# A change to a kernel

A Trainium2 kernel in raw Bass. Each change is traced through the code before it is run; then its result is given, and at the end why.

## The inputs

From the reference program:

~~~python
kernel_name = 'mk_vit_tower_cls_d4_tok_img1024_r4_820176'
~~~

The reference program's inputs, by name, type and shape:

~~~text
x: float32 [32, 3, 128, 128]
cls_tok: float32 [1, 1, 256]
L0_tok_W: float32 [256, 768]
L0_tok_b: float32 [256]
L0_attn_w_qkv: float32 [3072, 256]
L0_attn_w_proj: float32 [256, 1024]
L0_attn_b_proj: float32 [256]
L0_ffn_w1: float32 [256, 1024]
L0_ffn_b1: float32 [1024]
L0_ffn_w2: float32 [1024, 256]
L0_ffn_b2: float32 [256]
L1_attn_ln_gamma: float32 [256]
L1_attn_ln_beta: float32 [256]
L1_attn_w_qkv: float32 [3072, 256]
L1_attn_w_out: float32 [256, 1024]
L1_attn_b_out: float32 [256]
L1_ffn_Wg: float32 [256, 8]
L1_ffn_W1: float32 [8, 256, 512]
L1_ffn_W2: float32 [8, 256, 512]
L1_ffn_W3: float32 [8, 512, 256]
L2_attn_w_disp: float32 [256, 256]
L2_attn_b_disp: float32 [256]
L2_attn_w_val: float32 [256, 256]
L2_attn_b_val: float32 [256]
L2_attn_rel_pos_emb: float32 [32, 16]
L2_attn_w_state: float32 [16, 16]
L2_attn_b_state: float32 [16]
L2_attn_w_strain: float32 [16, 16]
L2_attn_b_strain: float32 [16]
L2_attn_w_state_i: float32 [16, 16]
L2_attn_w_state_j: float32 [16, 16]
L2_attn_w_pos: float32 [16, 16]
L2_attn_w_bond_out: float32 [16, 1]
L2_attn_b_bond_out: float32 [1]
L2_attn_w_damage: float32 [16, 16]
L2_attn_b_damage: float32 [16]
L2_attn_w_damage_out: float32 [16, 1]
L2_attn_b_damage_out: float32 [1]
L2_attn_w_cproj: float32 [256, 256]
L2_attn_b_cproj: float32 [256]
L2_ffn_wg: float32 [256, 16]
L2_ffn_bg: float32 [16]
L2_ffn_w1: float32 [16, 256, 64]
L2_ffn_b1: float32 [16, 64]
L2_ffn_w2: float32 [16, 64, 256]
L2_ffn_b2: float32 [16, 256]
L2_ffn_gamma: float32 [256]
L2_ffn_beta: float32 [256]
L3_attn_W_attn: float32 [256, 768]
L3_attn_b_attn: float32 [768]
L3_attn_W_proj: float32 [256, 256]
L3_attn_b_proj: float32 [256]
L3_ffn_Wg: float32 [256, 8]
L3_ffn_bg: float32 [8]
L3_ffn_W1: float32 [8, 256, 256]
L3_ffn_b1: float32 [8, 256]
L3_ffn_W2: float32 [8, 256, 256]
L3_ffn_b2: float32 [8, 256]
~~~

## The kernel

This version passes the check below. Parts that the changes do not touch are left out, as marked.

~~~python
import concourse.bass as bass
from concourse import mybir
from contextlib import ExitStack
f32 = mybir.dt.float32
bf16 = mybir.dt.bfloat16
ACT = mybir.ActivationFunctionType
ALU = mybir.AluOpType
AX = mybir.AxisListType
B, NPATCH, S, D = 32, 64, 65, 256
T = B * S
KC = D // 128
GS = 4
GT = GS * S
NG = B // GS
FT = 416
NF = T // FT
# ... lines 17 to 35 left out
    return ap.rearrange("p a b -> p (a b)")
def steps(nc, k, st, n):
    g = st.enter_context(nc.Fori(0, n))
# ... lines 39 to 53 stand in the diff
            @block.sync
            def _(sp):
                loads(sp)
        @block.tensor
        def _(pe):
            def mean(t):
                if t >= 2:
                    pe.wait_ge(k.centred, t - 1)
                for c in range(KC):
                    mm = nc.tensor.matmul(sums[t % 2][:, 0:FT], k.MEAN[:, :], src[:, c, cols[t]],
# ... lines 64 to 121 stand in the diff
        P = st.enter_context(nc.sbuf_tensor("patches", [128, 6, B * NPATCH], f32))
        WT = st.enter_context(nc.sbuf_tensor("tok_w", [128, 6, D], f32))
        block = st.enter_context(nc.Block())
# ... lines 125 to 127 left out
        def _(sp):
# ... lines 129 to 134 left out
            for dst, src in k.small_loads:
                sp.dma_start(dst, src).then_inc(k.small, 16)
# ... lines 137 to 139 left out
        def _(pool):
            nc.gpsimd.memset(k.MEAN[:, :], 1.0 / D).then_inc(k.consts, 1)
            nc.gpsimd.memset(k.ONES[:, :], 1.0).then_inc(k.consts, 1)
# ... lines 143 to 159 left out
        def _(act):
            act.wait_ge(k.tok_w, 48)
            for g in range(NG):
                for m in range(KC):
                    n = g * KC + m
                    act.wait_ge(k.filled, n + 1)
                    nc.scalar.activation(Hs[:, m, g * GS:(g + 1) * GS, 1:S],
                                         k.ps[n % 4][:, 0:G].rearrange("p (b s) -> p b s", s=NPATCH),
# ... lines 168 to 180 stand in the diff
    if r < 8:
        return half, (r // 4) * 8 + 4 * half + r % 4, None
    return half, None, r - 8
# ... lines 184 to 199 left out
def attention_fixed_point(nc, k):
    W = 2 * GT
    wsem, wcount = k.attn_loaded[0]
    with ExitStack() as st:
        def sb(name, shape, dt=f32):
            return st.enter_context(nc.sbuf_tensor(name, shape, dt))
        X = [sb("a0_x", [128, KC, GT]), sb("a0_x_next", [128, KC, GT])]
        QK = sb("a0_qk", [128, 16, GT])
        V = sb("a0_v", [S, GS, INNER])
# ... lines 209 to 240 left out
        def move(dve, i, t):
            _, n, w = qkv_place(QK, V, t)
            dve.wait_ge(k.signed, i + 1)
            nc.vector.scalar_tensor_tensor(C[0:n, i % 4, 0:w], SG[0:n, i % 4, 0:w], -HALF, C[0:n, i % 4, 0:w],
                                           ALU.mult, ALU.add).then_inc(k.moved, 1)
        def rounds(dve, i, t):
            dst, n, w = qkv_place(QK, V, t)
            dve.wait_ge(k.moved, i + 1)
            nc.vector.tensor_scalar(dst, C[0:n, i % 4, 0:w], MAGIC, -MAGIC, ALU.add, ALU.add).then_inc(k.rounded, 1)
# ... lines 250 to 280 left out
        def step(g, block, more):
# ... lines 282 to 348 left out
            def _(act):
                for u in range(NU + 3):
# ... lines 351 to 364 left out
                    if 1 <= u <= NU:
                        v = u - 1
                        act.wait_ge(k.summed, v + 1)
                        if v >= 1:
                            act.wait_ge(k.inverted, v)
                        nc.scalar.activation(LD[:, :].rearrange("p (r c) -> p r c", r=2), Sc[v % 2][0:S, :, 0:GT],
                                             ACT.Ln).then_inc(k.logged, 1)
                    if u < NU:
                        act.wait_ge(k.score_done, u + 1)
                        if u >= 2:
                            act.wait_ge(k.multiplied, u - 1)
                            act.wait_ge(k.summed, u - 1)
                        nc.scalar.activation(E[:, u % 2], SC[:, u % 2], ACT.Exp, scale=1.0 / QK8).then_inc(k.exped, 1)
                    if 1 <= u <= NU:
                        act.wait_ge(k.logged, v + 1)
                        if v >= 2:
                            act.wait_ge(k.multiplied, v - 1)
                        nc.scalar.activation(RD[:, v % 2], LD[:, :], ACT.Exp, scale=-1.0).then_inc(k.inverted, 1)
# ... lines 383 to 390 left out
            def _(dve):
# ... lines 392 to 399 left out
                for u in range(NU + 3):
# ... lines 401 to 414 left out
                    if 2 <= u <= NU + 1:
                        v = u - 2
                        pr = PR[:, v % 2]
                        dve.wait_ge(k.inverted, v + 1)
                        if v >= 2:
                            dve.wait_ge(k.weighted, v - 1)
                        nc.vector.tensor_tensor(pr, E[:, v % 2], RD[:, v % 2], ALU.mult).then_inc(k.multiplied, 1)
# ... lines 422 to 426 left out
                    if 2 <= u <= NU + 1:
                        dve.wait_ge(k.multiplied, v + 1)
# ... lines 429 to 436 left out
                    if u >= 3:
# ... lines 438 to 440 left out
                        nc.vector.scalar_tensor_tensor(CO[:, :], SO[:, :], -HALF, CO[:, :], ALU.mult,
# ... lines 442 to 449 left out
                for m in range(KC):
# ... lines 451 to 454 left out
                    nc.vector.scalar_tensor_tensor(C[:, m, 0:GT], SG[:, m, 0:GT], -HALF, C[:, m, 0:GT], ALU.mult,
# ... lines 456 to 466 left out
def ffn_piecewise(nc, k):
    NH = 8
    wsem, wcount = k.ffn0_loaded
    with ExitStack() as st:
        def sb(name, shape):
            return st.enter_context(nc.sbuf_tensor(name, shape, f32))
        SH = sb("f0_shifted", [128, 2, FT])
        XQ = sb("f0_rounded", [128, 2, FT])
        XS = sb("f0_left", [128, 2, FT])
# ... lines 476 to 480 left out
        g, block = steps(nc, k, st, NF)
# ... lines 482 to 500 left out
        def _(act):
            for m in range(NH):
                act.wait_ge(k.floored, m + 1)
# ... lines 504 to 506 left out
                nc.scalar.activation(Y0[:, m % 2], XS[:, m % 2], ACT.Gelu).then_inc(k.gelu0, 1)
                nc.scalar.activation(Y1[:, m % 2], XS[:, m % 2], ACT.Gelu, bias=k.EPS[:, 1:2]).then_inc(k.gelu1, 1)
# ... lines 509 to 514 stand in the diff
                    pool.wait_ge(k.multiplied, m - 1)
                nc.gpsimd.tensor_tensor(DY[:, m % 2], Y1[:, m % 2], Y0[:, m % 2], ALU.subtract).then_inc(k.subtracted, 1)
        @block.vector
        def _(dve):
            def segment(m):
# ... lines 520 to 523 left out
                                        ALU.add).then_inc(k.evicted, 1)
                dve.wait_ge(k.evicted, m + 1)
                nc.vector.tensor_scalar(XQ[:, m % 2], SH[:, m % 2], -FMAGIC, None, ALU.add).then_inc(k.quantised, 1)
# ... lines 527 to 535 stand in the diff
                nc.vector.scalar_tensor_tensor(DY[:, m % 2], XQ[:, m % 2], 4.0, DY[:, m % 2], ALU.mult,
                                               ALU.mult).then_inc(k.multiplied, 1)
                dve.wait_ge(k.multiplied, m + 1)
# ... lines 539 to 553 left out
def attention_softmax(nc, k):
    W = 2 * GT
    wsem, wcount = k.attn_loaded[1]
    with ExitStack() as st:
        def sb(name, shape, dt=f32):
            return st.enter_context(nc.sbuf_tensor(name, shape, dt))
        X = [sb("a1_x", [128, KC, GT]), sb("a1_x_next", [128, KC, GT])]
        QK = sb("a1_qk", [128, 16, GT])
        V = sb("a1_v", [S, GS, INNER])
# ... lines 563 to 574 left out
        def evict(act, i, t):
            dst, n, w = qkv_place(QK, V, t)
            act.wait_ge(k.filled, i + 1)
            nc.scalar.activation(dst, lin[i % 3][0:n, 0:w], ACT.Copy).then_inc(k.evicted, 1)
# ... lines 579 to 594 left out
        def step(g, block, more):
            Hg = k.H[:, :, bass.ds(g * GT, GT)]
            slots = SLOT_TILES if more else SLOT_TILES[:5] + [range(0)] * 6
# ... lines 598 to 603 left out
            def _(pe):
# ... lines 605 to 611 left out
                for u in range(NU + 3):
                    todo = list(slots[u])
                    if u < NU:
# ... lines 615 to 617 left out
                        if u >= 2:
                            pe.wait_ge(k.copied, u - 1)
# ... lines 620 to 636 left out
                    if 2 <= u <= NU + 1:
                        v = u - 2
                        h, s = v // GS, v % GS
                        pe.wait_ge(k.copied, v + 1)
# ... lines 641 to 653 left out
                pe.wait_ge(k.copied, NU)
# ... lines 655 to 663 left out
            def _(act):
# ... lines 665 to 671 left out
                for u in range(NU + 3):
                    todo = list(slots[u])
                    if u >= 3:
# ... lines 675 to 677 left out
                        nc.scalar.activation(OT[:, 4 * h:4 * h + 4, s * S:(s + 1) * S],
                                             PV[:, 0:GT].rearrange("p (j c) -> p j c", j=4), ACT.Copy).then_inc(k.out_done, 1)
# ... lines 680 to 683 left out
                    if 1 <= u <= NU:
# ... lines 685 to 688 left out
                        nc.scalar.activation(PT[:, v % 2].rearrange("p (r c) -> p r c", r=2), Sc[v % 2][0:S, :, 0:GT],
                                             ACT.Copy).then_inc(k.copied, 1)
                    qkv(todo[1:])
            @block.vector
            def _(dve):
                nc.vector.tensor_copy(X[0][:, :, :], k.XN[:, :, bass.ds(g * GT, GT)]).then_inc(k.xg, 1)
                for u in range(NU + 1):
                    if u < NU:
# ... lines 697 to 707 left out
                        nc.vector.tensor_tensor(sm, sm, MX[:, u % 2].unsqueeze(2).to_broadcast([S, 8, S]),
                                                ALU.subtract).then_inc(k.centred, 1)
# ... lines 710 to 712 left out
                        nc.vector.reciprocal(SUM[:, u % 2], SUM[:, u % 2]).then_inc(k.inverted, 1)
                        dve.wait_ge(k.inverted, u + 1)
                        nc.vector.tensor_tensor(sm, sm, SUM[:, u % 2].unsqueeze(2).to_broadcast([S, 8, S]),
                                                ALU.mult).then_inc(k.probs, 1)
# ... lines 717 to 726 left out
def gates(nc, k, kind, E, WG, bias, store):
# ... lines 728 to 730 left out
    with ExitStack() as st:
        def sb(name, shape):
            return st.enter_context(nc.sbuf_tensor(f"{name}_{k.gates}", shape, f32))
# ... lines 734 to 750 left out
        def _(pe):
            pe.wait_ge(k.gate_w, 16 * k.gate_loads)
# ... lines 753 to 770 left out
        def _(dve):
# ... lines 772 to 794 left out
            if kind == "top2":
# ... lines 796 to 798 left out
                nc.vector.tensor_tensor(M2[:, :], M2[:, :], M1[:, :], ALU.subtract).then_inc(k.centred, 1)
# ... lines 800 to 806 left out
            else:
                link(nc.vector.reduce_max(M1[:, :], L[:, :, :], AX.X))
                nc.vector.tensor_tensor(L[:, :, :], L[:, :, :], per_expert(M1[:, :]), ALU.subtract).then_inc(k.centred, 1)
# ... lines 810 to 862 left out
def experts(nc, k, kind, E, store, weights, WIDTH, NF1):
# ... lines 864 to 866 left out
    with ExitStack() as st:
        def sb(name, shape):
            return st.enter_context(nc.sbuf_tensor(f"{name}_{k.mixtures}", shape, f32))
# ... lines 870 to 948 left out
        def _(dve):
            for n in range(2 * NF + 1):
                if PAIR and n < 2 * NF:
                    if n >= 2:
                        dve.wait_ge(k.projected, n - 1)
                    for q in range(NF1):
                        j = n * NF1 + q
                        dve.wait_ge(k.signed, j + 1)
                        nc.vector.tensor_tensor(HID[:, n % 2, q, :], SU[:, j % 2], k.ps[2 * (j % 3) + 1][:, 0:FT],
                                                ALU.mult).then_inc(k.hidden, 1)
                if n >= 1:
# ... lines 960 to 967 left out
                    for m in range(KC):
                        if PAIR:
                            nc.vector.tensor_tensor(TY[:, m], k.ps[6 + m][:, 0:FT], gate, ALU.mult).then_inc(k.gated, 1)
                        else:
                            b = 4 * D + KC + m
                            nc.vector.scalar_tensor_tensor(TY[:, m], k.ps[6 + m][:, 0:FT], W[x][:, b:b + 1], gate,
                                                           ALU.add, ALU.mult).then_inc(k.gated, 1)
# ... lines 975 to 978 left out
def windows(nc, k, skewed):
# ... lines 980 to 983 left out
    with ExitStack() as st:
        def sb(name, shape, dt=f32):
            return st.enter_context(nc.sbuf_tensor(name, shape, dt))
# ... lines 987 to 1001 left out
        def cols(bank):
# ... lines 1003 to 1005 left out
        def front_load(act, g):
            nc.scalar.activation(XG[:, :, :], k.XN[:, :, bass.ds(g * GT, GT)], ACT.Copy).then_inc(k.xg, 1)
# ... lines 1008 to 1014 left out
        def state_product(pe):
            pe.wait_ge(k.centred, 1)
            for m in range(KC):
                nc.tensor.matmul(cols(k.ps[m]), STATE, rows(MD, m), start=True, stop=True).then_inc(k.filled, 1)
        def inner_products(pe, m):
# ... lines 1020 to 1026 left out
            nc.tensor.matmul(cols(bank[0]), WJ, rows(ST, m), start=False, stop=True).then_inc(k.filled, 1)
            nc.tensor.matmul(cols(bank[1]), NSTRAIN, disp, start=True, stop=False)
            nc.tensor.matmul(cols(bank[1]), WI, rows(ST, m), start=False, stop=True).then_inc(k.filled, 1)
            if m == 1:
                pe.wait_ge(k.evicted, 2 * KC + 4)
            nc.tensor.matmul(cols(bank[2]), WDAM, disp, start=True, stop=True).then_inc(k.filled, 1)
# ... lines 1033 to 1037 left out
        def evict_state(act):
            for m in range(KC):
                act.wait_ge(k.filled, KC + m + 1)
                nc.scalar.activation(rows(ST, m), cols(k.ps[m]), ACT.Identity, bias=k.A2B[:, 2:3]).then_inc(k.evicted, 1)
        def evict_inner(act, g, m):
# ... lines 1043 to 1045 left out
            nc.scalar.activation(rows(AS, m), cols(bank[0]), ACT.Identity).then_inc(k.evicted, 1)
            act.wait_ge(k.filled, 2 * KC + 3 * m + 2)
            nc.scalar.activation(rows(BS, m), cols(bank[1]), ACT.Identity, bias=k.A2B[:, 3:4]).then_inc(k.evicted, 1)
            act.wait_ge(k.filled, 2 * KC + 3 * m + 3)
            nc.scalar.activation(rows(AD, m), cols(bank[2]), ACT.Identity).then_inc(k.evicted, 1)
            nc.scalar.activation(rows(BD, m), cols(bank[2]), ACT.Identity, scale=-1.0, bias=k.A2B[:, 4:5]).then_inc(k.evicted, 1)
        def window_stage(dve, n):
# ... lines 1053 to 1062 left out
            elif n == 5:
                nc.vector.tensor_tensor(MD[:, :, :], src[:, :, LAGS - 1:PAD],
                                        k.INVC[:, :].unsqueeze(1).to_broadcast([128, R, S]), ALU.mult).then_inc(k.moved, 1)
            else:
                nc.vector.tensor_tensor(MD[:, :, :], MD[:, :, :], DP[:, :, LAGS - 1:PAD], ALU.subtract).then_inc(k.centred, 1)
# ... lines 1068 to 1076 left out
        def centre(dve, s):
# ... lines 1078 to 1085 left out
            nc.vector.tensor_tensor(WS[:, s], WS[:, s], MX[:, s].unsqueeze(1).to_broadcast([S, LAGS, HEADS]),
                                    ALU.subtract).then_inc(k.shifted, 1)
# ... lines 1088 to 1090 left out
        def normaliser(dve, g):
# ... lines 1092 to 1095 left out
            nc.vector.reciprocal(total, total).then_inc(k.inverted, 1)
# ... lines 1097 to 1126 left out
        with ExitStack() as loop:
# ... lines 1128 to 1141 left out
            def _(pe):
# ... lines 1143 to 1149 left out
                for j in range(LAGS // 4):
# ... lines 1151 to 1158 left out
                    for m in range(KC):
                        for kind in range(2):
                            for q in range(4):
                                lag, slot = LAG[4 * j + q], (4 * j + q) % SLOTS
                                rows32 = slice(32 * (3 - q), 32 * (4 - q))
                                mm = nc.tensor.matmul(cols(k.ps[4 * half + 2 * kind + m])[rows32, :, lag:S],
# ... lines 1165 to 1179 left out
            def sigmoid(act, half):
                for m in range(KC):
                    n = half * KC + m
                    act.wait_ge(k.bonded, 4 * half + 4)
                    if n >= 1:
                        act.wait_ge(k.multiplied, n)
# ... lines 1186 to 1188 left out
            def _(act):
                for n, lag in enumerate(LAG):
                    inner = U[:, n % SLOTS].rearrange("p a r s -> p (a r) s")[:, :, 0:S - lag]
                    act.wait_ge(k.added, n + 1)
                    if n % 4 == 3:
                        act.wait_ge(k.offset, n // 4 + 1)
# ... lines 1195 to 1210 left out
            def _(dve):
                def combine(half):
                    if half == 0:
                        dve.wait_ge(k.transposed, GS)
                    for m in range(KC):
# ... lines 1216 to 1219 left out
                        nc.vector.scalar_tensor_tensor(lg, SIG[:, :], -10.0, k.ps[4 * half + m][:, 0:GT], ALU.mult,
                                                       ALU.add).then_inc(k.multiplied, 1)
                        dve.wait_ge(k.multiplied, n + 1)
                        nc.vector.tensor_scalar(lg, lg, k.A2B[:, 6:7], None, ALU.add).then_inc(k.combined, 1)
                AS, BS, AD, BD = (of_group(ap, g) for ap in (ASs, BSs, ADs, BDs))
                for n, lag in enumerate(LAG):
                    w = S - lag
                    if n >= SLOTS:
                        dve.wait_ge(k.bonded, n // 4 - 2)
                    nc.vector.scalar_tensor_tensor(U[:, n % SLOTS, 0, :, 0:w], AS[:, :, 0:w], k.POS[:, lag:lag + 1],
                                                   BS[:, :, lag:S], ALU.add, ALU.add).then_inc(k.added, 1)
# ... lines 1231 to 1243 stand in the diff
            def _(sp):
                sp.wait_ge(k.zeroed, 16 * NG)
                store(sp, before)
# ... lines 1247 to 1266 left out
        mm = nc.tensor.matmul(out[r:r + 32, :], V32[:, s, 8 * c + h, :], PT[:, h * S:(h + 1) * S],
                              start=(h % 2 == 0), stop=(h % 2 == 1))
    return mm
def windows_out(nc, k, skewed):
# ... lines 1271 to 1273 left out
    with ExitStack() as st:
        def sb(name, shape, dt=f32):
            return st.enter_context(nc.sbuf_tensor(name, shape, dt))
# ... lines 1277 to 1301 left out
        def _(pe):
# ... lines 1303 to 1310 left out
            for n in range(NB + 1):
                if n < NB:
                    s, c = n // 2, n % 2
                    if c == 0:
                        pe.wait_ge(k.multiplied, s + 1)
                    if n >= 2:
                        pe.wait_ge(k.copied, n - 1)
# ... lines 1318 to 1322 left out
                if n >= 1:
                    v = n - 1
                    s, c = v // 2, v % 2
                    pe.wait_ge(k.copied, v + 1)
# ... lines 1327 to 1338 left out
        def _(act):
            for n in range(NB):
# ... lines 1341 to 1343 left out
                nc.scalar.activation(PT[:, n % 2].rearrange("p (r c) -> p r c", r=2), Tr[n % 2][0:S, :, 0:GT],
                                     ACT.Copy).then_inc(k.copied, 1)
        @block.vector
        def _(dve):
            def pairs(ap):
                return ap.rearrange("p (a e w) -> p a e w", e=2, w=DH3)
            def normalise(s):
                wd = WD[:, s, :].rearrange("p (c h) -> p c h", h=HEADS)
                dve.wait_ge(k.arrived[s], 16)
                nc.vector.tensor_tensor(wd, wd, k.RSUM[:, bass.ds(g * GS + s, 1), :].to_broadcast([S, S, HEADS]),
                                        ALU.mult).then_inc(k.multiplied, 1)
# ... lines 1355 to 1371 left out
def small_tables(nc, k):
    with nc.Block() as block:
# ... lines 1374 to 1378 left out
        def _(act):
            act.wait_ge(k.a2_w, 16 * k.a2_loads)
            act.wait_ge(k.filled, 1)
            nc.scalar.activation(k.POS[:, :], k.ps[0][:, 0:LAGS], ACT.Copy).then_inc(k.evicted, 1)
            nc.scalar.mul(k.A2W["nstrain"], k.A2W["strain"], -1.0).then_inc(k.evicted, 1)
# ... lines 1384 to 1392 stand in the diff
    with ExitStack() as st:
        def sb(name, shape, dt=f32):
            return st.enter_context(nc.sbuf_tensor(name, shape, dt))
# ... lines 1396 to 1406 left out
                nc.vector.tensor_copy(SELB[:, :], SEL[:, :]).then_inc(k.selected, 1)
        g, block = steps(nc, k, st, NF)
# ... lines 1409 to 1415 stand in the diff
                    pe.wait_ge(k.hidden, m - 2)
                for c in range(KC):
                    nc.tensor.matmul(k.ps[m % 3][:, 0:FT], k.F2W1[:, c, m * 128:(m + 1) * 128], k.XN[:, c, cols],
                                     start=(c == 0), stop=(c == KC - 1))
                nc.tensor.matmul(k.ps[3 + m % 3][:, 0:FT], k.EXB[:, m * 128:(m + 1) * 128], SELB[:, cols],
                                 start=True, stop=True).then_inc(k.filled, 1)
            for m in range(KC):
                nc.tensor.matmul(k.ps[6 + m][:, 0:FT], k.F2B2[:, m * 128:(m + 1) * 128], SEL[:, cols], start=True, stop=False)
# ... lines 1424 to 1437 left out
        def _(dve):
            for m in range(NH):
                dve.wait_ge(k.gelu0, m + 1)
                nc.vector.tensor_tensor(HID[:, m, :], GL[:, m % 2], k.ps[3 + m % 3][:, 0:FT], ALU.mult).then_inc(k.hidden, 1)
            dve.wait_ge(k.projected, 1)
            for m in range(KC):
                x = k.XN[:, m, cols]
# ... lines 1445 to 1454 left out
def attention_narrow(nc, k):
    NU = KC * GS
    W = 2 * GT
    with ExitStack() as st:
        def sb(name, shape, dt=f32):
            return st.enter_context(nc.sbuf_tensor(name, shape, dt))
        X = [sb("a3_x_next", [128, KC, GT]), sb("a3_x", [128, KC, GT])]
        QK = sb("a3_qk", [128, 4, GT])
# ... lines 1463 to 1502 left out
        with nc.Block() as block:
# ... lines 1504 to 1508 left out
            def _(pe):
                pe.wait_ge(k.a3_w, 32)
# ... lines 1511 to 1522 left out
        def step(g, block, more):
# ... lines 1524 to 1526 left out
            def _(pool):
                for u in range(NU):
# ... lines 1529 to 1533 left out
                    nc.gpsimd.tensor_tensor(KX[:, u % 2], QK[:, 2 + c, s * S:(s + 1) * S].unsqueeze(1).to_broadcast([128, 8, S]),
                                            k.HEADM[:, :].unsqueeze(2).to_broadcast([128, 8, S]), ALU.mult).then_inc(k.spread, 1)
            @block.tensor
            def _(pe):
                for u in range(NU + 3):
                    if u < NU:
                        c, s = u // GS, u % GS
                        pe.wait_ge(k.spread, u + 1)
# ... lines 1542 to 1550 left out
                    if u >= 3:
                        v = u - 3
                        c, s = v // GS, v % GS
                        pe.wait_ge(k.copied, v + 1)
# ... lines 1555 to 1567 left out
                    if 2 <= u <= NU + 1:
                        v = u - 2
                        pe.wait_ge(k.probs, v + 1)
                        if v >= 1:
                            pe.wait_ge(k.copied, v)
# ... lines 1573 to 1584 left out
            def _(act):
                nc.scalar.activation(X[1][:, :, :], k.XN[:, :, bass.ds(g * GT, GT)], ACT.Copy).then_inc(k.xg, 1)
                if more:
                    nc.scalar.activation(X[0][:, :, :], k.XN[:, :, bass.ds((g + 1) * GT, GT)], ACT.Copy).then_inc(k.xg, 1)
                for u in range(NU + 3):
                    if u >= 3:
# ... lines 1591 to 1593 left out
                        nc.scalar.activation(OT[:, c, s * S:(s + 1) * S], PV[:, 0:S], ACT.Copy).then_inc(k.out_moved, 1)
# ... lines 1595 to 1599 left out
                    if first <= u < first + 2:
                        if u == first:
                            act.wait_ge(k.scored, GS)
                            act.wait_ge(k.spread, GS)
                        evict(act, 3 + u - first, u - first, 0)
                    if 2 <= u <= NU + 1:
# ... lines 1606 to 1609 left out
                        nc.scalar.activation(PT[:, v % 2].rearrange("p (r c) -> p r c", r=2), Tr[0:S, :, 0:GT],
                                             ACT.Copy).then_inc(k.copied, 1)
            @block.vector
            def _(dve):
                def centre(u):
# ... lines 1615 to 1618 left out
                    nc.vector.tensor_tensor(SM[:, u % 3].rearrange("p (r j c) -> p r j c", r=2, c=S),
                                            Sc[u % 2][0:S, :, 0:GT].rearrange("p r (j c) -> p r j c", c=S),
                                            k.MASK[:, :].unsqueeze(1).unsqueeze(1).to_broadcast([S, 2, 4, S]),
# ... lines 1622 to 1625 left out
                    nc.vector.tensor_tensor(sm, sm, MX[:, u % 3].unsqueeze(2).to_broadcast([S, 8, S]),
                                            ALU.subtract).then_inc(k.centred, 1)
                def normalise(v):
# ... lines 1629 to 1632 left out
                    nc.vector.reciprocal(SUM[:, v % 3], SUM[:, v % 3]).then_inc(k.inverted, 1)
                    dve.wait_ge(k.inverted, v + 1)
                    nc.vector.tensor_tensor(sm, sm, SUM[:, v % 3].unsqueeze(2).to_broadcast([S, 8, S]),
                                            ALU.mult).then_inc(k.probs, 1)
# ... lines 1637 to 1656 left out
def write_out(nc, k, out):
    with nc.Block() as block:
        @block.sync
        def _(sp):
# ... lines 1661 to 1667 stand in the diff
             "score_signed score_moved score_done out_signed score_clipped multiplied prob_moved "
             "out_clipped biased added floored gelu0 gelu1 subtracted quantised offset masked maxed "
             "rowsum transposed copied gated hidden loaded prefetched padded bonded "
             "spread values arrived0 arrived1 arrived2 arrived3 routed combined").split()
def tower(nc, d, out, last=9):
    ctx = ExitStack()
    with ctx:
        k = Ctx()
        k.d = d
        k.dev = last + 1 if last < 8 else 0
        k.gates = k.mixtures = k.stores = k.first_loads = 0
        k.norms = 0
        def sb(name, shape, dt=f32):
            return ctx.enter_context(nc.sbuf_tensor(name, shape, dt))
# ... lines 1682 to 1685 left out
        k.WA = sb("weights_a", [128, 8192])
        k.WB = sb("weights_b", [128, 6144])
        k.WQKV = k.WA[:, 0:6144].rearrange("p (k n) -> p k n", k=KC)
        k.WPROJ = k.WA[:, 6144:8192].rearrange("p (k n) -> p k n", k=8)
        k.F0W1 = k.WB[:, 0:2048].rearrange("p (k n) -> p k n", k=KC)
# ... lines 1691 to 1696 stand in the diff
        k.A0B = sb("attn0_bias", [128, KC])
        k.F0B = sb("ffn0_bias", [128, 8 + KC])
        k.A1LN = sb("attn1_gamma_beta", [128, 2 * KC])
# ... lines 1700 to 1705 left out
        k.BG2, k.BG3 = sb("router_bias_2", [S, 16]), sb("router_bias_3", [S, 8])
        k.RANKS = sb("expert_ranks", [S, 16])
# ... lines 1708 to 1714 stand in the diff
        k.A2B = sb("attn2_biases", [128, 9])
        k.A2VB = sb("attn2_value_bias", [S, D])
        k.LOGW = sb("attn2_logit_weights", [128, 2, 56])
# ... lines 1718 to 1723 left out
        k.F2W1 = k.WA[:, 0:2048].rearrange("p (k n) -> p k n", k=KC)
        k.F2W2 = k.WA[:, 2048:4096].rearrange("p (k n) -> p k n", k=8)
        k.F2B1, k.F2B2 = sb("ffn2_b1", [128, 8]), sb("ffn2_b2", [16, D])
        k.F2LN = sb("ffn2_gamma_beta", [128, 2 * KC])
        k.A3W = k.WA[:, 4096:5632].rearrange("p (k n) -> p k n", k=KC)
        k.A3P = k.WA[:, 5632:6144].rearrange("p (k n) -> p k n", k=KC)
# ... lines 1730 to 1736 stand in the diff
        k.a2_list += [(k.A2B[:, :], "a2b"), (k.A2VB[:, :], "a2vb"), (k.LOGW[:, :, :], "logw"), (k.REL[:, :], "rel"),
                      (k.WPOS[:, :], "wpos"), (k.INVC[:, :], "invc"), (k.LMASK[:, :], "lmask")]
        k.gate_loads, k.a2_loads = len(k.gate_list), len(k.a2_list)
        k.PS = ctx.enter_context(nc.psum_tensor("banks", [128, 8, 512], f32))
        k.ps = [k.PS[:, i] for i in range(8)]
        (k.filled, k.evicted, k.logged, k.summed, k.centred, k.squared, k.varied, k.rooted, k.inverted,
         k.normed, k.shifted, k.xg, k.moved, k.rounded, k.scored, k.exped, k.probs, k.out_moved, k.weighted,
         k.out_done, k.projected, k.signed, k.clipped, k.score_signed, k.score_moved, k.score_done,
         k.out_signed, k.score_clipped, k.multiplied, k.prob_moved, k.out_clipped, k.biased, k.added,
         k.floored, k.gelu0, k.gelu1, k.subtracted, k.quantised, k.offset, k.masked, k.maxed, k.rowsum,
         k.transposed, k.copied, k.gated, k.hidden, k.loaded, k.prefetched, k.padded, k.bonded,
         k.spread, k.values, k.arrived0, k.arrived1, k.arrived2, k.arrived3, k.routed,
# ... lines 1749 to 1758 left out
        k.gate_w, k.a2_w, k.a2f_w, k.a3_w = (sem(n) for n in ("router_loaded", "attn2_loaded", "ffn2_loaded", "attn3_loaded"))
# ... lines 1760 to 1764 left out
        def load_tables(sp):
            for dst, n in k.gate_list:
                sp.dma_start(dst, d[n]).then_inc(k.gate_w, 16)
        def load_attn1(sp):
            load_attn(sp, 1)
            for dst, n in k.a2_list:
                sp.dma_start(dst, d[n]).then_inc(k.a2_w, 16)
            for b in range(0, B, GS):
                sp.dma_start(skewed[b:b + GS].rearrange("b (t c) -> t b c", c=(S + LAGS) * HEADS),
# ... lines 1774 to 1779 stand in the diff
        def load_attn(sp, i):
            sp.dma_start(k.WQKV, d[f"attn{i}_wqkv"].rearrange("k p n -> p k n")).then_inc(k.attn_w, 16)
            sp.dma_start(k.WPROJ, d[f"attn{i}_wproj"].rearrange("k p n -> p k n")).then_inc(k.attn_w, 16)
# ... lines 1783 to 1816 left out
        if last >= 8:
            layernorm(nc, k, k.H, k.XN)
            gates(nc, k, "top1", 8, k.WG3, k.BG3[:, :], gate3)
            experts(nc, k, "gelu", 8, gate3, d["experts3"], 4 * D + 2 * KC, 2)
        write_out(nc, k, out)
def laid_out(x):
# ... lines 1823 to 1857 left out
    a["bg2"], a["bg3"] = rows(x["L2_ffn_bg"]), rows(x["L3_ffn_bg"])
    a["ranks"] = rows(16 - np.arange(16)).astype(f)
    a["later"] = rows(S - 1 - np.arange(S), 128).astype(f)
    a["ex"] = (np.arange(16)[:, None] == np.arange(1024)[None, :] // 64).astype(f)
# ... lines 1862 to 1917 left out
~~~

## The check

Each version is built for the chip and then run in the instruction-level simulator with its race detector on. The run must end, and the outputs must be finite and agree with the reference within bounds. A version can fail by a data race, a semaphore race, a deadlock, NaN or inf, wrong values, a read of memory that it has not written, or a refusal by the build. The simulator fills memory that was never written with NaN and refuses most reads of bytes that still belong to an earlier tile.

## Change 1, to the kernel above

~~~diff
--- before.py
+++ after.py
@@ -39,15 +39,17 @@
     st.callback(nc.all_engine_barrier, sems_to_clear=k.step_sems)
     return g, st.enter_context(nc.Block())
 def layernorm(nc, k, src, dst, affine=None, loads=None):
-    sums, variance = k.ps[0:2], k.ps[2:4]
+    sums, variance, spread = k.ps[0:2], k.ps[2:4], k.ps[4:6]
+    Q = FT // 4
     k.norms += 1
     with ExitStack() as st:
         def sb(name, shape):
             return st.enter_context(nc.sbuf_tensor(f"{name}_{k.norms}", shape, f32))
         XC = sb("ln_centred", [128, NF, KC, FT])
         SQ = sb("ln_squares", [128, 2, KC, FT])
-        SD = sb("ln_std", [128, 2, FT])
-        RS = sb("ln_rstd", [128, 2, FT])
+        SD = sb("ln_std", [128, 2, Q])
+        RS = sb("ln_rstd_folded", [128, 2, Q])
+        RB = sb("ln_rstd", [128, 2, FT])
         block = st.enter_context(nc.Block())
         cols = [slice(t * FT, (t + 1) * FT) for t in range(NF)]
         if loads:
@@ -64,58 +66,83 @@
                                           start=(c == 0), stop=(c == KC - 1))
                 mm.then_inc(k.summed, 1)
             mean(0)
-            for t in range(NF):
+            for t in range(NF + 1):
                 if t + 1 < NF:
                     mean(t + 1)
-                pe.wait_ge(k.squared, t + 1)
-                if t >= 2:
-                    pe.wait_ge(k.rooted, t - 1)
-                for c in range(KC):
-                    mm = nc.tensor.matmul(variance[t % 2][:, 0:FT], k.MEAN[:, :], SQ[:, t % 2, c, :],
-                                          start=(c == 0), stop=(c == KC - 1))
-                mm.then_inc(k.varied, 1)
+                if t < NF:
+                    pe.wait_ge(k.squared, t + 1)
+                    if t >= 2:
+                        pe.wait_ge(k.rooted, t - 1)
+                    for c in range(KC):
+                        for b in range(4):
+                            mm = nc.tensor.matmul(variance[t % 2][32 * b:32 * b + 32, 0:Q], k.MEAN[:, 0:32],
+                                                  SQ[:, t % 2, c, b * Q:(b + 1) * Q], start=(c == 0), stop=(c == KC - 1))
+                    mm.then_inc(k.varied, 1)
+                if t >= 1:
+                    u = t - 1
+                    pe.wait_ge(k.inverted, u + 1)
+                    if u >= 2:
+                        pe.wait_ge(k.copied, u - 1)
+                    for b in range(4):
+                        mm = nc.tensor.matmul(spread[u % 2][:, b * Q:(b + 1) * Q], k.PICK[:, b, :], RS[:, u % 2, :],
+                                              start=True, stop=True)
+                    mm.then_inc(k.spread, 1)
         @block.scalar
         def _(act):
-            for t in range(NF + 1):
+            for t in range(NF + 2):
                 if t < NF:
                     act.wait_ge(k.centred, t + 1)
                     if t >= 2:
                         act.wait_ge(k.varied, t - 1)
                     nc.scalar.activation(SQ[:, t % 2], XC[:, t], ACT.Square).then_inc(k.squared, 1)
-                if t >= 1:
-                    act.wait_ge(k.varied, t)
-                    if t >= 3:
-                        act.wait_ge(k.inverted, t - 2)
-                    nc.scalar.activation(SD[:, (t - 1) % 2], variance[(t - 1) % 2][:, 0:FT], ACT.Sqrt,
+                if 1 <= t <= NF:
+                    u = t - 1
+                    act.wait_ge(k.varied, u + 1)
+                    if u >= 2:
+                        act.wait_ge(k.inverted, u - 1)
+                    nc.scalar.activation(SD[:, u % 2], variance[u % 2][:, 0:Q], ACT.Sqrt,
                                          bias=k.EPS[:, 0:1]).then_inc(k.rooted, 1)
+                if t >= 2:
+                    u = t - 2
+                    act.wait_ge(k.spread, u + 1)
+                    if u >= 2:
+                        act.wait_ge(k.normed, u - 1)
+                    nc.scalar.activation(RB[:, u % 2], spread[u % 2][:, 0:FT], ACT.Copy).then_inc(k.copied, 1)
             if affine:
                 for t in range(NF):
-                    act.wait_ge(k.normed, t + 1)
+                    if t < NF - 1:
+                        act.wait_ge(k.normed, t + 1)
+                    else:
+                        act.wait_ge(k.multiplied, 1)
                     for c in range(KC):
                         nc.scalar.activation(dst[:, c, cols[t]], dst[:, c, cols[t]], ACT.Identity,
                                              scale=affine[:, c:c + 1],
                                              bias=affine[:, KC + c:KC + c + 1]).then_inc(k.shifted, 1)
         @block.gpsimd
         def _(pool):
-            for t in range(NF):
-                pool.wait_ge(k.inverted, t + 1)
+            for t in range(NF - 1):
+                pool.wait_ge(k.copied, t + 1)
                 nc.gpsimd.tensor_tensor(dst[:, :, cols[t]], XC[:, t],
-                                        RS[:, t % 2].unsqueeze(1).to_broadcast([128, KC, FT]),
+                                        RB[:, t % 2].unsqueeze(1).to_broadcast([128, KC, FT]),
                                         ALU.mult).then_inc(k.normed, 1)
         @block.vector
         def _(dve):
-            for t in range(NF + 2):
+            for t in range(NF + 1):
                 if t < NF:
                     dve.wait_ge(k.summed, t + 1)
                     nc.vector.tensor_tensor(XC[:, t], src[:, :, cols[t]],
                                             sums[t % 2][:, 0:FT].unsqueeze(1).to_broadcast([128, KC, FT]),
                                             ALU.subtract).then_inc(k.centred, 1)
-                if t >= 2:
-                    u = t - 2
+                if t >= 1:
+                    u = t - 1
                     dve.wait_ge(k.rooted, u + 1)
                     if u >= 2:
-                        dve.wait_ge(k.normed, u - 1)
+                        dve.wait_ge(k.spread, u - 1)
                     nc.vector.reciprocal(RS[:, u % 2], SD[:, u % 2]).then_inc(k.inverted, 1)
+            dve.wait_ge(k.copied, NF)
+            nc.vector.tensor_tensor(dst[:, :, cols[NF - 1]], XC[:, NF - 1],
+                                    RB[:, (NF - 1) % 2].unsqueeze(1).to_broadcast([128, KC, FT]),
+                                    ALU.mult).then_inc(k.multiplied, 1)
     nc.all_engine_barrier(sems_to_clear=k.step_sems)
 def tokens(nc, k):
     with ExitStack() as st:
@@ -168,13 +195,16 @@
                                          ACT.Identity, bias=k.TOKB[:, m:m + 1]).then_inc(k.evicted, 1)
         @block.vector
         def _(dve):
+            nc.vector.memset(k.PICK[:, :, :], 0.0).then_inc(k.copied, 1)
+            dve.wait_ge(k.copied, 1)
+            for b in range(4):
+                nc.vector.memset(k.PICK[32 * b:32 * b + 1, b, :], 1.0).then_inc(k.copied, 1)
             dve.wait_ge(k.tok_w, 48)
             for m in range(KC):
                 nc.vector.tensor_copy(Hs[:, m, :, 0], k.CLS[:, m:m + 1].to_broadcast([128, B])).then_inc(k.centred, 1)
     nc.all_engine_barrier(sems_to_clear=k.step_sems)
 HALF_TILES = 8 + GS
-SLOT_TILES = [range(0, 3), range(3, 6), range(6, 8), range(8, 10), range(10, 12), range(12, 14), range(14, 16),
-              range(16, 18), range(18, 20), range(20, 22), range(22, 24)]
+SLOT_TILES = [range(0, 3), range(3, 6), range(6, 9), range(9, 10), range(10, 12), range(12, 13), range(13, 15), range(15, 17), range(17, 19), range(19, 21), range(21, 24)]
 NU = 2 * GS
 def qkv_tile(t):
     half, r = 1 - t // HALF_TILES, t % HALF_TILES
@@ -509,6 +539,9 @@
         @block.gpsimd
         def _(pool):
             for m in range(NH):
+                pool.wait_ge(k.quantised, m + 1)
+                pool.wait_ge(k.floored, m + 1)
+                nc.gpsimd.tensor_tensor(XQ[:, m % 2], XQ[:, m % 2], XS[:, m % 2], ALU.subtract).then_inc(k.offset, 1)
                 pool.wait_ge(k.gelu0, m + 1)
                 pool.wait_ge(k.gelu1, m + 1)
                 if m >= 2:
@@ -527,9 +560,6 @@
                 nc.vector.tensor_scalar(SH[:, m % 2], SH[:, m % 2], -FMAGIC, -SFLOOR, ALU.add, ALU.add).then_inc(k.moved, 1)
                 dve.wait_ge(k.moved, m + 1)
                 nc.vector.tensor_scalar(XS[:, m % 2], SH[:, m % 2], SMAGIC, -SMAGIC, ALU.add, ALU.add).then_inc(k.floored, 1)
-                dve.wait_ge(k.quantised, m + 1)
-                dve.wait_ge(k.floored, m + 1)
-                nc.vector.tensor_tensor(XQ[:, m % 2], XQ[:, m % 2], XS[:, m % 2], ALU.subtract).then_inc(k.offset, 1)
             def interpolate(m):
                 dve.wait_ge(k.subtracted, m + 1)
                 dve.wait_ge(k.offset, m + 1)
@@ -1231,13 +1261,13 @@
                     if n % 4 == 3:
                         nc.vector.tensor_tensor(U[:, n % SLOTS, 1, :, 0:w], AD[:, :, 0:w], BD[:, :, lag:S],
                                                 ALU.add).then_inc(k.offset, 1)
-                    if n % 3 == 3 - 1 and n // 3 < GS:
+                    if n % 3 == 2 and n // 3 < GS:
                         centre(dve, n // 3)
-                    if 14 <= n < 14 + 7:
+                    if 14 <= n < 21:
                         window_stage(dve, n - 14)
-                    if n == 19 + 2:
+                    if n == 21:
                         combine(0)
-                    if n == 19 + 4:
+                    if n == 23:
                         normaliser(dve, before)
                 combine(1)
             @block.sync
@@ -1384,9 +1414,9 @@
             act.wait_ge(k.evicted, 2)
         @block.vector
         def _(dve):
-            dve.wait_ge(k.gate_w, 16 * k.gate_loads)
+            dve.wait_ge(k.a2f_w, 48)
             nc.vector.memset(k.ZEROB[:, :], 0.0).then_inc(k.copied, 1)
-            nc.vector.tensor_copy(k.EXB[:, :], k.EX[:, :]).then_inc(k.copied, 1)
+            nc.vector.tensor_copy(k.EXB[:, :], k.EX).then_inc(k.copied, 1)
     nc.all_engine_barrier(sems_to_clear=k.step_sems)
 def ffn_slots(nc, k, store):
     NH = 8
@@ -1409,7 +1439,7 @@
         cols = bass.ds(g * FT, FT)
         @block.tensor
         def _(pe):
-            pe.wait_ge(k.a2f_w, 32)
+            pe.wait_ge(k.a2f_w, 48)
             for m in range(NH):
                 if m >= 3:
                     pe.wait_ge(k.gelu0, m - 2)
@@ -1661,7 +1691,7 @@
             sp.dma_start(out.rearrange("k p n -> p k n"), k.H[:, :, :]).then_inc(k.stored, 16)
             if k.dev:
                 sp.wait_ge(k.gate_w, 16 * k.gate_loads); sp.wait_ge(k.a2_w, 16 * k.a2_loads); sp.wait_ge(k.zeroed, 16 * NG)
-                if k.dev > 4: sp.wait_ge(k.a2f_w, 32); sp.wait_ge(k.a3_w, 32)
+                if k.dev > 4: sp.wait_ge(k.a2f_w, 48); sp.wait_ge(k.a3_w, 32)
             sp.wait_ge(k.stored, k.stores + 16)
 STEP_SEMS = ("filled evicted logged summed centred squared varied rooted inverted normed shifted xg "
              "moved rounded scored exped probs out_moved weighted out_done projected signed clipped "
@@ -1691,6 +1721,7 @@
         k.F0W2 = k.WB[:, 2048:4096].rearrange("p (k n) -> p k n", k=8)
         k.MEAN = sb("mean_weights", [128, 128])
         k.ONES = sb("ones", [128, 128])
+        k.PICK = sb("pick_row", [128, 4, 128])
         k.EPS = sb("small_constants", [128, 2])
         k.TOKB = sb("tok_bias", [128, KC])
         k.CLS = sb("class_token", [128, KC])
@@ -1708,7 +1739,7 @@
         k.LATER = sb("later_positions", [128, S])
         k.TB = TRI_BLOCK
         k.TRI = sb("earlier_in_block", [128, k.TB * k.TB])
-        k.EX, k.EXB = sb("expert_rows", [16, 1024]), sb("expert_rows_bf16", [16, 1024], bf16)
+        k.EX, k.EXB = k.WA[0:16, 6144:7168], sb("expert_rows_bf16", [16, 1024], bf16)
         A2 = {"disp": [128, KC, D], "val": [128, KC, D], "proj": [128, KC, D]}
         A2.update({n: [128, 128] for n in ("strain", "nstrain", "wj", "wi", "wdam", "state")})
         k.A2W = {n: sb(f"attn2_{n}", shape)[tuple(slice(None) for _ in shape)] for n, shape in A2.items()}
@@ -1730,7 +1761,7 @@
         k.A3B, k.A3VB = sb("attn3_biases", [128, 6]), sb("attn3_value_bias", [S, D])
         k.HEADM = sb("head_of_channel", [128, 8])
         k.gate_list = [(k.WG1[:, :, :], "wg1"), (k.WG2[:, :, :], "wg2"), (k.WG3[:, :, :], "wg3"), (k.BG2[:, :], "bg2"),
-                       (k.BG3[:, :], "bg3"), (k.RANKS[:, :], "ranks"), (k.LATER[:, :], "later"), (k.TRI[:, :], "tri"), (k.EX[:, :], "ex"),
+                       (k.BG3[:, :], "bg3"), (k.RANKS[:, :], "ranks"), (k.LATER[:, :], "later"), (k.TRI[:, :], "tri"),
                        (k.F2B1[:, :], "f2b1"), (k.F2B2[:, :], "f2b2"), (k.F2LN[:, :], "f2ln"), (k.A3B[:, :], "a3b"),
                        (k.A3VB[:, :], "a3vb"), (k.HEADM[:, :], "headm")]
         k.a2_list = [(k.A2W[n], "a2" + n) for n in A2 if n != "nstrain"]
@@ -1774,6 +1805,7 @@
                              k.ZEROS[:, :].unsqueeze(1).to_broadcast([S, GS, (S + LAGS) * HEADS])).then_inc(k.zeroed, 16)
         def load_late(sp):
             sp.dma_start(k.F2W1, d["f2w1"].rearrange("k p n -> p k n")).then_inc(k.a2f_w, 16)
+            sp.dma_start(k.EX, d["ex"]).then_inc(k.a2f_w, 16)
             sp.dma_start(k.F2W2, d["f2w2"].rearrange("k p n -> p k n")).then_inc(k.a2f_w, 16)
             sp.dma_start(k.A3W, d["a3w"].rearrange("k p n -> p k n")).then_inc(k.a3_w, 16)
             sp.dma_start(k.A3P, d["a3p"].rearrange("k p n -> p k n")).then_inc(k.a3_w, 16)
~~~

### Trace

1. Hunks in order.
- `layernorm`: variance goes to four 32-partition strips of `ps[2:4]`, `Q = 104`. `SD`/`RS` shrink, `RB` is new, and `spread` uses `ps[4:6]` with semaphores `spread`, `copied`, `multiplied`. The last multiply moves to Vector.
- `tokens`: memsets of `k.PICK`, incrementing `copied`.
- `SLOT_TILES`: new cuts of 0..24.
- `ffn_piecewise`: the `XQ - XS` subtract moves to GpSimd.
- `windows`: constants respelled.
- `small_tables`, `ffn_slots`, `write_out`: `a2f_w` waits become 48.
- `tower`: `PICK` added; `EX` becomes `k.WA[0:16, 6144:7168]`, leaves `gate_list` and joins `load_late`.

2. Variance values. NF = 2080/416 = 5. For each c, four matmuls with stationary `k.MEAN[:, 0:32]` (K=128, M=32) and moving `SQ[:, t % 2, c, b*104:(b+1)*104]` write partitions 32b..32b+31, columns 0..103. Do the interleaved starts clear one another? By the Trainium skill's PSUM page, the first matmul of a group clears the bank only on the 32-partition quadrants it writes. At c=0 each b clears its own quadrant, and at c=1 each b adds there. All 128 partitions are filled before `SD[:, u % 2]` is computed from `variance[u % 2][:, 0:Q]`. Start partition 96 is a legal column tile, and b=3 ends at column 416, within FT.

3. Spread. `PICK[:, b, :]` is zero except row 32b, which is one. Each output is therefore row 32b of `RS` repeated over 128 partitions, written to columns b*104..b*104+103. Row 32b holds the reciprocal deviations of strip b, so the columns line up. Four starts in one bank clear only bits, and each group is a single matmul, so earlier data survives. Every `RS` row is finite, so the zero rows add no NaN. 416 fp32 fit a bank.

4. Tensor waits by hand.
- t=0: mean(1), variance 0 (squared 1).
- t=1: mean(2) (centred 1), variance 1, spread 0 (inverted 1).
- t=3: variance 3 (squared 4, rooted 2), spread 2 (inverted 3, copied 1).
- t=5: spread 4 (inverted 5, copied 3).

`variance[t % 2]` is rewritten after rooted t-1, which covers tile t-2. `spread[u % 2]` is rewritten after copied u-1, likewise.

5. Scalar and Vector against that.
- Scalar t=2: SQ2 (centred 3, varied 1), root 1 (varied 2), RB0 (spread 1).
- Does centred 3 come? Vector t=2 follows reciprocal 0, which needs rooted 1 from Scalar t=1. Mean(2) is issued before spread 0. It comes.
- Scalar t=4: SQ4 needs centred 5. Vector t=4 follows reciprocal 2 (rooted 3 from Scalar t=3, spread 1). Mean(4) is at Tensor t=3, behind spread 1. It comes.
- Scalar t=6: RB4 needs spread 5, hence inverted 5 from Vector t=5 (rooted 5 from Scalar t=5), and normed 3, of the 4 that GpSimd gives.

There is no cycle.

6. Buffer reuse in `layernorm`. `SD` is rewritten after inverted u-1, `RS` after spread u-1, `RB` after normed u-1. The tail's `RB[:, 0]` was written at u=4 after normed 3, so GpSimd had finished tile 2 there. The tail waits `copied, NF` = 5, which also orders `XC[:, 4]`: Scalar waited centred 5 before squaring. GpSimd's reads of `XC[:, t]` are ordered through `copied` in the same way. The affine loop waits normed 1..4, then multiplied 1, matching four GpSimd tiles and one Vector tile. Each semaphore has one incrementing engine, and all three are named in `STEP_SEMS`. This closes.

7. `PICK` initialisation. The zero memset increments `copied` to 1, a wait of 1 follows, then four one-row memsets at partitions 0, 32, 64 and 96. The closing barrier of `tokens` separates these from a later `layernorm` and clears `copied`. Whether a left-out line of `tokens` waits on `copied` is not visible; its printed Scalar body does not, and its Vector body does so only in that wait of 1.

8. `SLOT_TILES`. Cumulative ends were 3,6,8,10,12,14,16,18,20,22,24; now 3,6,9,10,12,13,15,17,19,21,24. All 24 tiles appear once over 11 slots, and `[:5]` still ends at 12 = HALF_TILES. Does a consumer lose a tile? Half-1 Q/K tiles 0..7 are needed by unit 4 and end in slot 2. V tiles 8..11 end in slot 4, before unit 4's value product at u=6. Does a tile overwrite too early? Tile 12 (half 0 of the next group) stays in slot 5, after scores 0..3. Tile 20 is in slot 9, after value units 0..3 finish at u=5. One-tile slots give an empty `todo[1:]`, and empty slots already occur through `range(0)`. The staging waits are by running index where printed (`filled, i + 1`, `moved, i + 1`); the rest of that schedule is left out.

9. `ffn_piecewise`. GpSimd at m waits quantised m+1 and floored m+1, subtracts, then waits for the gelus. Operands are fp32 SBUF, legal there. `interpolate(m)` waits `offset, m + 1`. Could segment(m+2) overwrite `XQ` or `XS` under the GpSimd read? Two slots of `XQ` already require interpolate(m) to precede segment(m+2), since interpolate reads `XQ[:, m % 2]`; that function waits offset m+1 first. The loop itself is left out. Cycle check: offset m+1 also stands behind subtract m-1, which needs segment m-1 and multiplied m-2, all earlier. The two removed waits are covered through `offset`. Closes on that ordering.

10. `windows`: 14+7=21, 19+2=21, 19+4=23, 3-1=2. Nothing changes.

11. `EX` bytes. `WPROJ` covers columns 6144..8191 of `WA`; `A3P` ends at 6144. `load_late` also writes `F2W1` over `WQKV` columns, so it already belongs after attention 1 has finished with those. Could it be issued while `WPROJ` is still read? Its call is left out. `if k.dev > 4` places it from stage last=4 onward, consistent with the normalisation behind attention 1 and its barrier.

12. `a2f_w`. Three DMAs give 48; the waits in `small_tables`, `ffn_slots` and `write_out` are all 48, so no partial count is used. Could `small_tables` hang because `load_late` is issued later? It prepares `POS` and `EXB`, used in attention 2 and ffn 2, but its call site is left out. The printed lines show no earlier call. `k.EX` is already an access pattern, so passing it bare to `tensor_copy` is valid. `gate_loads` is a `len`, so it follows the removed entry. `EXB` is read by `ffn_slots` after the barrier.

13. Was the old `gate_w` wait needed elsewhere? `gates` has its own Tensor wait on `16 * k.gate_loads`, so router tables do not depend on `small_tables`.

14. Weighing. Printed lines show no fault. The riskiest new access is the `EX` load over `WPROJ` columns with the `small_tables` wait on it: `a2f_w, 48` closes the read, while issue order rests on left-out calls. Next is the recut tile schedule. In `layernorm`, `dve.wait_ge(k.copied, NF)` closes the tail. The forecast is a pass, with a hang in `small_tables` as the main alternative.

Verdict before the run: it passes the check (chance of passing: 83 in 100).

### Result

The version passed the check.

## Why change 1 passed

A near version failed with a data race:

~~~text
PsumBankConflict: PSUM bank conflict (core 0): PE WRITE(banks) and the earlier PE WRITE(banks) both use PSUM bank 4, partitions 0-31, and nothing orders them: the earlier instruction is PE instruction #119 and engine PE is only synchronized with PE instructions through #108. PSUM collision: two Tensor Engine matmuls from different row tiles (stationary operands at SBUF partitions 0 and 32, tiling mode 32x128) write the same PSUM bank quadrant (partitions 0-127 and 0-127) without ordering. The PE array runs different row tiles of one tiling mode concurrently; on trn2 this is NRT error 1004 (PSUM_COLLISION) at 4 or more fp32 columns per matmul and silently wrong sums at 1-2 columns.
[cut]
~~~

From that version to this one (the hunks that bear on the fault; 14 others are left out):

~~~diff
--- before.py
+++ after.py
@@ -85,6 +85,6 @@
                         pe.wait_ge(k.copied, u - 1)
                     for b in range(4):
-                        mm = nc.tensor.matmul(spread[u % 2][:, b * Q:(b + 1) * Q], k.ONES[32 * b:32 * b + 1, :],
-                                              RS[32 * b:32 * b + 1, u % 2, :], start=True, stop=True)
+                        mm = nc.tensor.matmul(spread[u % 2][:, b * Q:(b + 1) * Q], k.PICK[:, b, :], RS[:, u % 2, :],
+                                              start=True, stop=True)
                     mm.then_inc(k.spread, 1)
         @block.scalar
~~~

The place most likely to break is the spread product, where four matmuls of one tile write column ranges of the same bank of `spread[u % 2]`. The near version used `k.ONES[32 * b:32 * b + 1, :]` with `RS[32 * b:32 * b + 1, u % 2, :]`. Its stationary operands start at SBUF partitions 0, 32, 64 and 96, so they are different row tiles, and each writes all 128 output partitions of that bank. The message names this: row tiles at partitions 0 and 32, tiling mode 32x128, bank 4, which is `ps[4]`, the first `spread` bank.

The deciding rule is in the message and in the Trainium skill's PSUM page: different row tiles of one tiling mode may not write one bank and quadrant at the same time, and Tensor queue order does not separate them.

This version uses `k.PICK[:, b, :]` and `RS[:, u % 2, :]`. Both start at partition 0 and span 128, so every matmul uses the full height of the array. The zeros in `PICK` select row 32b. The variance strips also contract over 128 partitions and differ only in column tile, writing separate quadrants. The skill allows different column tiles to use one bank on disjoint partitions.

The trace in hindsight. The forecast was right. Steps 2 to 6 carry the layernorm argument, but step 3 settled only has-written bits and values; it never asked about row tiles, the fault that `PICK` prevents. Step 2 checked quadrants and column tiles for the variance strips soundly. Steps 7, 8, 9, 11 and 12 rested partly on left-out lines: waits on `copied` in `tokens`, the rest of the tile schedule, the `ffn_piecewise` loop, and where `load_late` and `small_tables` are called. The pass settles those doubts for the simulator only; no chip run is shown.

To carry over. When several matmuls write one PSUM bank and quadrant, check the start partition and height of their stationary and moving operands: slices at partitions 0, 32, 64 and 96 in one tiling mode are different row tiles that program order does not separate, while full 128-partition operands are not.
